# Multi-head latent attention gated by a position-assigned expert feed-forward layer

A Trainium2 kernel in raw Bass, and a series of changes to it. Each change is traced through the code, then its result is given.

`build` runs three phases in turn: `prepare` normalises the tokens and builds split weight products, `experts` computes the feed-forward values into `z_dram`, and `attend` does latent attention, gating and the residual. In `prepare` the sync engine loads one sample at a time into a half of `x_in`, the vector engine takes its statistics, gpsimd turns variances into `rstd`, and the vector engine writes `xn`. The tensor engine transposes `xn` into `bank[0]` and `bank[1]`; the scalar engine copies the high part to `xt_h`, the vector engine subtracts to get the low part `xt_l`, and both are stored to `xt_dram`. In this loop the order between engines comes from semaphores counted per sample, such as `s_xn`, `s_var`, `s_rstd`, `s_tr`, `s_hi` and `s_lo`, some of which start with credit for buffers that are free at first.

## The inputs

The reference program's inputs, by name, type and shape:

~~~text
L0_attn_hidden_states: float32 [8, 512, 256]
L0_attn_q_a_w: float32 [192, 256]
L0_attn_q_a_ln_w: float32 [192]
L0_attn_q_b_w: float32 [3072, 192]
L0_attn_kv_a_w: float32 [128, 256]
L0_attn_kv_a_ln_w: float32 [64]
L0_attn_kv_b_w: float32 [4096, 64]
L0_attn_o_w: float32 [256, 2048]
L0_ffn_w1: float32 [8, 256, 1024]
L0_ffn_b1: float32 [8, 1024]
L0_ffn_w2: float32 [8, 1024, 256]
L0_ffn_b2: float32 [8, 256]
~~~

## The kernel

This version passes the check below. Parts that the changes do not touch are left out, as marked.

~~~python
from contextlib import ExitStack
import numpy as np
import concourse.bass as bass
from concourse import mybir
FP32 = mybir.dt.float32
FP32R = mybir.dt.float32r
FP16 = mybir.dt.float16
BF16 = mybir.dt.bfloat16
ALU = mybir.AluOpType
ACT = mybir.ActivationFunctionType
P = 128
BATCH, SEQ, DIM = 8, 512, 256
TOKENS = BATCH * SEQ
HEADS, NOPE, ROPE, VDIM = 16, 128, 64, 128
QK = NOPE + ROPE
Q_LORA, KV_LORA = 192, 64
EXPERTS, FF = 8, 1024
CAP = SEQ // EXPERTS
LN_EPS, RMS_EPS = 1e-5, 1e-6
SCALE = QK ** -0.5
ROPE_THETA = 10000.0
TILES = SEQ // P
KD = DIM // P
GROUPS = 4
GH = HEADS // GROUPS
HW = KV_LORA + ROPE
GW = GH * HW
LATENT = Q_LORA + KV_LORA + ROPE
UNITS = HEADS * TILES
FT = FF // P
P_SCALE = 2.0 ** 12
C_SCALE = 2.0 ** 8
NEG = -3.0e38
def fp(ap):
    return ap.bitcast(FP32)
def build(nc, x, q_a_w, q_a_ln, q_b_w, kv_a_w, kv_a_ln, kv_b_w, o_w, w1, b1, w2, b2, cos_t, sin_t, out):
    z_dram = nc.dram_tensor("z_scratch", [TOKENS, DIM], FP32, kind="Internal").ap()
    xt_dram = nc.dram_tensor("xt_scratch", [P, 2, KD, TOKENS], FP32, kind="Internal").ap()
    ctx = ExitStack()
    with ctx:
        def sb(name, shape, dt=FP32, where=ctx):
            return where.enter_context(nc.sbuf_tensor(name, shape, dt))
        bank = [ctx.enter_context(nc.psum_tensor(f"bank{i}", [P, 512], FP32)) for i in range(8)]
        keep = dict(
            ident=sb("ident", [P, P]),
            ident_bf=sb("ident_bf", [P, P], BF16),
            mask=sb("mask", [P, SEQ]),
            minus_half=sb("minus_half", [P, TILES]),
            cos=sb("cos", [P, TILES, ROPE]),
            sin=sb("sin", [P, TILES, ROPE]),
            wa_h=sb("wa_h", [P, KD, LATENT], FP32R),
            wa_l=sb("wa_l", [P, KD, LATENT], FP32R),
            wq_h=sb("wq_h", [P, 2, HEADS * HW], FP32R),
            wq_l=sb("wq_l", [P, 2, HEADS * HW], FP32R),
# ... lines 55 to 58 left out
        with ExitStack() as two:
            xt_h = two.enter_context(nc.sbuf_tensor("xt_h", [P, KD, TOKENS], FP32R))
            xt_l = two.enter_context(nc.sbuf_tensor("xt_l", [P, KD, TOKENS], FP32R))
            with ExitStack() as own:
                prepare(nc, own, bank, keep, xt_h, xt_l, xt_dram, x, q_a_w, q_a_ln, q_b_w, kv_a_w, kv_a_ln,
                        kv_b_w, o_w, b1, cos_t, sin_t)
            with ExitStack() as own:
                experts(nc, own, bank, keep, xt_h, xt_l, z_dram, w1, w2, b2)
        with ExitStack() as own:
            attend(nc, own, bank, keep, xt_dram, z_dram, x, out)
def prepare(nc, own, bank, keep, xt_h, xt_l, xt_dram, x, q_a_w, q_a_ln, q_b_w, kv_a_w, kv_a_ln, kv_b_w, o_w,
            b1, cos_t, sin_t):
    def sb(name, shape, dt=FP32):
        return own.enter_context(nc.sbuf_tensor(name, shape, dt))
    def sem(name):
        return own.enter_context(nc.semaphore(name))
    ident, ident_bf, mask, minus_half = keep["ident"], keep["ident_bf"], keep["mask"], keep["minus_half"]
    x_in = sb("x_in", [P, 2 * TILES, DIM])
    xn = sb("xn", [P, TILES, DIM])
    stats = sb("stats", [P, TILES, 6])
    mean_var = sb("mean_var", [P, TILES, 2])
    rstd = sb("rstd", [P, TILES])
    wa_in = sb("wa_in", [P, 3, DIM])
    wqn = sb("wqn", [P, HEADS, 2 * P])
    wqr = sb("wqr", [ROPE, HEADS, 2 * P])
    wk = sb("wk", [P, HEADS, KV_LORA])
    wv = sb("wv", [P, HEADS, KV_LORA])
    wo_in = sb("wo_in", [P, KD, HEADS * VDIM])
    wot = sb("wot", [P, 2, 2, DIM])
    b1_in = sb("b1_in", [EXPERTS * FT, P])
    q_ln = sb("q_ln", [P, 2])
    kv_ln = sb("kv_ln", [P, KV_LORA])
    s_x = [sem("x_loaded_even"), sem("x_loaded_odd")]
    s_const = sem("constants_made")
    s_w = sem("weights_loaded")
    s_var = sem("variance_ready")
    s_eps = sem("eps_added")
    s_rstd = sem("rstd_ready")
    s_xn = sem("xn_ready")
    s_tr = sem("transposes_done")
    s_hi = sem("transpose_hi_copied")
    s_lo = sem("transpose_lo_copied")
    s_xt = sem("transposes_stored")
    s_dve = sem("statistics_ready")
    s_passed = sem("waits_passed")
    s_gain = sem("gains_applied")
    s_job = sem("weight_product_done")
    s_job_hi = sem("weight_hi_copied")
    s_job_free = sem("weight_bank_free")
    q_b_rows = q_b_w.rearrange("(h f) r -> f h r", f=QK)
    kv_b_rows = kv_b_w.rearrange("(h f) r -> f h r", f=NOPE + VDIM)
    jobs = [("down", k) for k in range(KD)] + [("bias", 0)]
    jobs += [("query", (g, i)) for g in range(GROUPS) for i in range(2)]
    jobs += [("o_transpose", 0)]
    for j in range(HEADS // 2):
        if j + 1 < HEADS // 2:
            jobs += [("o_transpose", j + 1)]
        jobs += [("output", j)]
    by_scalar = [kind in ("down", "query", "output") for kind, _ in jobs]
    def hi_copies(n):
        return sum(by_scalar[:n])
    with nc.Block() as block:
        @block.sync
        def _(sp):
            with sp.Fori(0, BATCH // 2) as i:
                for odd in range(2):
                    b = 2 * i + odd
                    sp.wait_ge(s_xn, TILES * (b + 1))
                    sp.dma_start(x_in[:, odd * TILES:(odd + 1) * TILES, :],
                                 x[bass.ds(b * SEQ, SEQ), :].rearrange("(t p) d -> p t d", p=P)).then_inc(s_x[odd], 16)
        @block.gpsimd
        def _(pool):
            pool.memset(ident[:], 0.0).then_inc(s_const, 1)
            pool.memset(ident_bf[:], 0.0).then_inc(s_const, 1)
            pool.memset(mask[:], 0.0).then_inc(s_const, 1)
            pool.memset(minus_half[:], -0.5).then_inc(s_const, 1)
            pool.wait_ge(s_const, 4)
            for m in (ident, ident_bf):
                pool.affine_select(out=m[:], in_=m[:], compare_op=ALU.not_equal, fill=1.0, base=0,
                                   pattern=[[-1, P]], channel_multiplier=1).then_inc(s_const, 1)
            pool.affine_select(out=mask[:, SEQ - P:], in_=mask[:, SEQ - P:], compare_op=ALU.is_ge, fill=NEG,
                               base=0, pattern=[[-1, P]], channel_multiplier=1).then_inc(s_const, 1)
            with pool.Fori(0, BATCH // 2) as i:
                for odd in range(2):
                    b = 2 * i + odd
                    pool.wait_ge(s_var, b + 1)
                    pool.sem_inc(s_passed, 1)
                    pool.tensor_scalar(rstd[:], mean_var[:, :, 1], LN_EPS, None, ALU.add).then_inc(s_eps, 1)
                    pool.wait_ge(s_eps, b + 1)
                    pool.tensor_tensor(rstd[:], rstd[:], minus_half[:, 0:TILES], ALU.pow).then_inc(s_rstd, 1)
        @block.scalar
        def _(act):
            for dst, src in (
                (wa_in[:, 0, :], q_a_w[0:P, :]),
                (wa_in[0:Q_LORA - P, 1, :], q_a_w[P:Q_LORA, :]),
                (wa_in[Q_LORA - P:P, 1, :], kv_a_w[0:KV_LORA, :]),
                (wa_in[0:ROPE, 2, :], kv_a_w[KV_LORA:KV_LORA + ROPE, :]),
                (b1_in[:, :], b1.rearrange("e (k p) -> (e k) p", p=P)),
                (q_ln[:, 0:1], q_a_ln[0:P].unsqueeze(1)),
                (q_ln[0:64, 1:2], q_a_ln[P:Q_LORA].unsqueeze(1)),
                (q_ln[64:P, 1:2], q_a_ln[P:Q_LORA].unsqueeze(1)),
                (kv_ln[:, :], kv_a_ln.unsqueeze(0).to_broadcast([P, KV_LORA])),
                (wqn[:, :, 0:Q_LORA], q_b_rows[0:NOPE]),
                (wqr[:, :, 0:Q_LORA], q_b_rows[NOPE:QK]),
                (wqn[:, :, Q_LORA:], q_b_rows[0:NOPE, :, P:Q_LORA]),
                (wqr[:, :, Q_LORA:], q_b_rows[NOPE:QK, :, P:Q_LORA]),
                (wk[:, :, :], kv_b_rows[0:NOPE]),
                (wv[:, :, :], kv_b_rows[NOPE:NOPE + VDIM]),
                (wo_in[:, :, :], o_w.rearrange("(t p) n -> p t n", p=P)),
                (keep["cos"][:, :, :], cos_t.rearrange("(t p) f -> p t f", p=P)),
                (keep["sin"][:, :, :], sin_t.rearrange("(t p) f -> p t f", p=P)),
            ):
                act.dma_start(dst, src).then_inc(s_w, 16)
            with act.Fori(0, BATCH // 2) as i:
                for odd in range(2):
                    b = 2 * i + odd
                    for k in range(KD):
                        act.wait_ge(s_tr, KD * b + k + 1)
                        act.copy(xt_h[:, k, bass.ds(b * SEQ, SEQ)], bank[k][:, :]).then_inc(s_hi, 1)
                    act.wait_ge(s_lo, KD * (b + 2))
                    act.wait_ge(s_hi, KD * (b + 1))
                    act.dma_start(xt_dram[:, 0, :, bass.ds(b * SEQ, SEQ)], fp(xt_h[:, :, bass.ds(b * SEQ, SEQ)])) \
                        .then_inc(s_xt, 16)
                    act.dma_start(xt_dram[:, 1, :, bass.ds(b * SEQ, SEQ)], fp(xt_l[:, :, bass.ds(b * SEQ, SEQ)])) \
                        .then_inc(s_xt, 16)
            act.wait_ge(s_gain, 2)
            for n, (kind, at) in enumerate(jobs):
                if not by_scalar[n]:
                    continue
                act.wait_ge(s_job, n + 1)
                ps = bank[4 + n % 4]
                if kind == "down":
                    ins = act.copy(keep["wa_h"][:, at, :], ps[:, 0:LATENT])
                elif kind == "query":
                    g, i = at
                    ins = act.activation(keep["wq_h"][:, i, g * GW:(g + 1) * GW], ps[:, :], ACT.Copy,
                                         scale=q_ln[:, i:i + 1])
                else:
                    ins = act.activation(keep["wo_h"][:, at, :], ps[:, 0:DIM], ACT.Copy,
                                         scale=1.0 / (P_SCALE * C_SCALE))
                ins.then_inc(s_job_hi, 1)
            act.wait_ge(s_xt, 32 * BATCH)
        @block.vector
        def _(dve):
            dve.sem_inc(s_xn, 2 * TILES)
            dve.sem_inc(s_lo, KD)
            dve.sem_inc(s_job_free, 4)
            with dve.Fori(0, BATCH // 2) as i:
                for odd in range(2):
                    b = 2 * i + odd
                    dve.wait_ge(s_x[odd], 16 * (i + 1))
                    for t in range(TILES):
                        ins = dve.bn_stats(stats[:, t, :], x_in[:, odd * TILES + t, :])
                    ins.then_inc(s_dve, 1)
                    dve.wait_ge(s_dve, b + 1)
                    dve.sem_inc(s_passed, 1)
                    for t in range(TILES):
                        ins = dve.bn_aggr(mean_var[:, t, :], stats[:, t, :])
                    ins.then_inc(s_var, 1)
                    dve.wait_ge(s_var, b + 1)
                    dve.wait_ge(s_rstd, b + 1)
                    for t in range(TILES):
                        dve.tensor_scalar(xn[:, t, :], x_in[:, odd * TILES + t, :],
                                          mean_var[:, t, 0:1], rstd[:, t:t + 1],
                                          ALU.subtract, ALU.mult).then_inc(s_xn, 1)
                    for k in range(KD):
                        dve.wait_ge(s_hi, KD * b + k + 1)
                        dve.tensor_tensor(xt_l[:, k, bass.ds(b * SEQ, SEQ)], bank[k][:, :],
                                          fp(xt_h[:, k, bass.ds(b * SEQ, SEQ)]), ALU.subtract).then_inc(s_lo, 1)
            dve.wait_ge(s_w, 16 * 18)
            for w in (wk, wv):
                dve.tensor_tensor(w[:, :, :], w[:, :, :],
                                  kv_ln[:, :].unsqueeze(1).to_broadcast([P, HEADS, KV_LORA]),
                                  ALU.mult).then_inc(s_gain, 1)
            for n, (kind, at) in enumerate(jobs):
                if by_scalar[n]:
                    dve.wait_ge(s_job_hi, hi_copies(n) + 1)
                else:
                    dve.wait_ge(s_job, n + 1)
                ps = bank[4 + n % 4]
                if kind == "down":
                    ins = dve.tensor_tensor(keep["wa_l"][:, at, :], ps[:, 0:LATENT], fp(keep["wa_h"][:, at, :]),
                                            ALU.subtract)
                elif kind == "bias":
                    ins = dve.tensor_copy(keep["b1t"][:, :], ps[:, 0:EXPERTS * FT])
                elif kind == "query":
                    g, i = at
                    cols = slice(g * GW, (g + 1) * GW)
                    ins = dve.scalar_tensor_tensor(keep["wq_l"][:, i, cols], ps[:, :], q_ln[:, i:i + 1],
                                                   fp(keep["wq_h"][:, i, cols]), ALU.mult, ALU.subtract)
                elif kind == "o_transpose":
                    ins = dve.tensor_copy(wot[:, at % 2, :, :], ps[:, :].rearrange("p (h n) -> p h n", h=2))
                else:
                    ins = dve.scalar_tensor_tensor(keep["wo_l"][:, at, :], ps[:, 0:DIM], 1.0 / (P_SCALE * C_SCALE),
                                                   fp(keep["wo_h"][:, at, :]), ALU.mult, ALU.subtract)
                ins.then_inc(s_job_free, 1)
        @block.tensor
        def _(pe):
            pe.wait_ge(s_const, 7)
            with pe.Fori(0, BATCH // 2) as i:
                for odd in range(2):
                    b = 2 * i + odd
                    pe.wait_ge(s_xn, 2 * TILES + TILES * (b + 1))
                    for k in range(KD):
                        pe.wait_ge(s_lo, KD * b + k + 1)
                        for t in range(TILES):
                            ins = pe.transpose(bank[k][:, t * P:(t + 1) * P], xn[:, t, k * P:(k + 1) * P], ident[:, :])
                        ins.then_inc(s_tr, 1)
            pe.wait_ge(s_gain, 2)
            for n, (kind, at) in enumerate(jobs):
                pe.wait_ge(s_job_free, n + 1)
                ps = bank[4 + n % 4]
                if kind == "down":
                    for i, rows in enumerate((P, P, ROPE)):
                        ins = pe.transpose(ps[:, i * P:i * P + rows], wa_in[0:rows, i, at * P:(at + 1) * P],
                                           ident[0:rows, 0:rows])
                elif kind == "bias":
                    ins = pe.transpose(ps[:, 0:EXPERTS * FT], b1_in[:, :], ident[0:EXPERTS * FT, 0:EXPERTS * FT])
                elif kind == "query":
                    g, i = at
                    for j in range(GH):
                        h = g * GH + j
                        rows = slice(i * P, (i + 1) * P)
                        pe.matmul(ps[:, j * HW:j * HW + KV_LORA], wqn[:, h, rows], wk[:, h, :], start=True, stop=True)
                        ins = pe.matmul(ps[:, j * HW + KV_LORA:(j + 1) * HW], wqr[:, h, rows], ident[0:ROPE, 0:ROPE],
                                        start=True, stop=True)
                elif kind == "o_transpose":
                    for hh in range(2):
                        for k in range(KD):
                            c = (2 * at + hh) * VDIM
                            ins = pe.transpose(ps[:, hh * DIM + k * P:hh * DIM + (k + 1) * P],
                                               wo_in[:, k, c:c + VDIM], ident[:, :])
                else:
                    pe.wait_ge(s_job_free, 4 + jobs.index(("o_transpose", at)) + 1)
                    for hh in range(2):
                        ins = pe.matmul(ps[hh * 64:hh * 64 + 64, 0:DIM], wv[:, 2 * at + hh, :],
                                        wot[:, at % 2, hh, :], start=True, stop=True)
                ins.then_inc(s_job, 1)
def experts(nc, own, bank, keep, xt_h, xt_l, z_dram, w1, w2, b2):
    def sb(name, shape, dt=FP32):
        return own.enter_context(nc.sbuf_tensor(name, shape, dt))
    def sem(name):
        return own.enter_context(nc.semaphore(name))
    w1_in = sb("w1_in", [P, KD, FF])
    w2_in = sb("w2_in", [P, FT, DIM])
    w1_h, w1_l = sb("w1_h", [P, KD, FF], FP32R), sb("w1_l", [P, KD, FF], FP32R)
    w2_h, w2_l = sb("w2_h", [P, FT, DIM], FP32R), sb("w2_l", [P, FT, DIM], FP32R)
    gelu = sb("gelu", [P, 2, CAP * BATCH])
    act_h = sb("act_h", [P, 4, CAP * BATCH], FP32R)
    act_l = sb("act_l", [P, 4, CAP * BATCH], FP32R)
    z = sb("z", [P, TILES, DIM])
    b2_all = sb("b2_all", [P, EXPERTS, DIM])
    up = bank[0:4]
    down = bank[4:8]
    LAG = 2
    s_w1 = sem("w1_loaded")
# ... lines 315 to 329 left out
    z_rows = z_dram.rearrange("(q o e c) d -> o c e q d", o=2, e=EXPERTS, c=CAP)
    with nc.Block() as block:
        @block.sync
        def _(sp):
            sp.dma_start(w1_in[:, :, :], w1_rows[:, 0]).then_inc(s_w1, 16)
            sp.dma_start(w2_in[:, :, :], w2_rows[:, 0]).then_inc(s_w2, 16)
            sp.dma_start(b2_all[:, :, :], b2.unsqueeze(0).to_broadcast([P, EXPERTS, DIM])).then_inc(s_b2, 16)
            sp.sem_inc(s_zst, 32)
            with sp.Fori(0, EXPERTS) as e:
                sp.wait_ge(s_w1s, FT * (e + 1))
                sp.dma_start(w1_in[:, :, :], w1_rows[:, bass.ds((e + 1) % EXPERTS, 1)]
                             .rearrange("p e k f -> p (e k) f")).then_inc(s_w1, 16)
                sp.wait_ge(s_w2s, FT * (e + 1))
                sp.dma_start(w2_in[:, :, :], w2_rows[:, bass.ds((e + 1) % EXPERTS, 1)]
                             .rearrange("p e k n -> p (e k) n")).then_inc(s_w2, 16)
                sp.wait_ge(s_z, TILES * (e + 2))
                for o in range(2):
                    sp.dma_start(z_rows[o][:, bass.ds(e, 1)].rearrange("c e q d -> c (e q) d"),
                                 z[o * CAP:(o + 1) * CAP, :, :]).then_inc(s_zst, 16)
            sp.wait_ge(s_w1, 16 * (EXPERTS + 1))
            sp.wait_ge(s_w2, 16 * (EXPERTS + 1))
            sp.wait_ge(s_zst, 32 * (EXPERTS + 1))
        def w1_tile(w, k):
            return w[:, :, k * P:(k + 1) * P]
        @block.scalar
        def _(act):
            def split_w1(loads, k):
                act.wait_ge(s_w1, 16 * loads)
                act.copy(w1_tile(w1_h, k), w1_tile(w1_in, k)).then_inc(s_w1h, 1)
            def split_w2(loads, k):
                act.wait_ge(s_w2, 16 * loads)
                act.copy(w2_h[:, k, :], w2_in[:, k, :]).then_inc(s_w2h, 1)
            act.sem_inc(s_gelu, 4)
            for k in range(FT):
                split_w1(1, k)
            for k in range(FT):
                split_w2(1, k)
            with act.Fori(0, EXPERTS) as e:
                for k in range(FT + LAG + 1):
                    if k < FT:
                        act.wait_ge(s_up, FT * e + k + 1)
                        act.wait_ge(s_act, FT * e + k + 1)
                        act.activation(gelu[:, k % 2, :], up[k % 4][:, :], ACT.Gelu,
                                       bias=keep["b1t"][:, bass.ds(e * FT + k, 1)]).then_inc(s_gelu, 1)
                        split_w1(e + 2, k)
                    if k > LAG:
                        act.wait_ge(s_down, 4 + FT * e + k - LAG)
                        split_w2(e + 2, k - LAG - 1)
        @block.vector
        def _(dve):
            def split_w1(done, k):
                dve.wait_ge(s_w1h, done + k + 1)
                dve.tensor_tensor(w1_tile(w1_l, k), w1_tile(w1_in, k), fp(w1_tile(w1_h, k)),
                                  ALU.subtract).then_inc(s_w1s, 1)
            def split_w2(done, k):
                dve.wait_ge(s_w2h, done + k + 1)
                dve.tensor_tensor(w2_l[:, k, :], w2_in[:, k, :], fp(w2_h[:, k, :]),
                                  ALU.subtract).then_inc(s_w2s, 1)
            dve.sem_inc(s_act, 2)
            dve.sem_inc(s_z, TILES)
            for k in range(FT):
                split_w1(0, k)
            for k in range(FT):
                split_w2(0, k)
            dve.wait_ge(s_b2, 16)
            with dve.Fori(0, EXPERTS) as e:
                for k in range(FT + LAG + 1):
                    if k < FT:
                        dve.wait_ge(s_gelu, 4 + FT * e + k + 1)
                        dve.wait_ge(s_down, FT * e + k + 1)
                        dve.tensor_copy(act_h[:, k % 4, :], gelu[:, k % 2, :]).then_inc(s_act_h, 1)
                        dve.wait_ge(s_act_h, FT * e + k + 1)
                        dve.tensor_tensor(act_l[:, k % 4, :], gelu[:, k % 2, :], fp(act_h[:, k % 4, :]),
                                          ALU.subtract).then_inc(s_act, 1)
                        split_w1(FT * (e + 1), k)
                    if k > LAG:
                        split_w2(FT * (e + 1), k - LAG - 1)
                dve.wait_ge(s_down, 4 + FT * (e + 1))
                dve.wait_ge(s_zst, 32 * (e + 1))
                for t in range(TILES):
                    dve.tensor_tensor(z[:, t:t + 1, :], down[t][:, 0:DIM].unsqueeze(1),
                                      b2_all[:, bass.ds(e, 1), :], ALU.add).then_inc(s_z, 1)
        @block.tensor
        def _(pe):
            pe.sem_inc(s_down, 4)
            x_h = xt_h[:, :, :].rearrange("p k (b s) -> p k b s", s=SEQ)
            x_l = xt_l[:, :, :].rearrange("p k (b s) -> p k b s", s=SEQ)
            with pe.Fori(0, EXPERTS) as e:
                for k in range(FT + LAG):
                    if k < FT:
                        pe.wait_ge(s_w1s, FT * e + k + 1)
                        pe.wait_ge(s_gelu, FT * e + k + 1)
                        ps = up[k % 4][:, :].rearrange("p (b c) -> p b c", c=CAP)
                        n = 0
                        for d in range(KD):
                            for w, xx in ((w1_h, x_h), (w1_l, x_h), (w1_h, x_l)):
                                ins = pe.matmul(ps, w[:, d, k * P:(k + 1) * P], xx[:, d, :, bass.ds(e * CAP, CAP)],
                                                start=(n == 0), stop=(n == 3 * KD - 1))
                                n += 1
                        ins.then_inc(s_up, 1)
                    if k >= LAG:
                        j = k - LAG
                        pe.wait_ge(s_act, 2 + FT * e + j + 1)
                        pe.wait_ge(s_w2s, FT * e + j + 1)
                        if j == 0:
                            pe.wait_ge(s_z, TILES * (e + 1))
                        for t in range(TILES):
                            cols = slice(t * P, (t + 1) * P)
                            n = 0
                            for a, w in ((act_h, w2_h), (act_h, w2_l), (act_l, w2_h)):
                                ins = pe.matmul(down[t][:, 0:DIM], a[:, j % 4, cols], w[:, j, :],
                                                start=(j == 0 and n == 0), stop=(j == FT - 1 and n == 2))
                                n += 1
                        ins.then_inc(s_down, 1)
def attend(nc, own, bank, keep, xt_dram, z_dram, x, out):
    def sb(name, shape, dt=FP32):
        return own.enter_context(nc.sbuf_tensor(name, shape, dt))
    def sem(name):
        return own.enter_context(nc.semaphore(name))
    ident, mask, cos, sin = keep["ident"], keep["mask"], keep["cos"], keep["sin"]
    xs = sb("xs", [P, 2, KD, SEQ], FP32R)
    squares = sb("squares", [P, 2, Q_LORA + KV_LORA])
    mean_sq = sb("mean_sq", [P, 2, 2])
# ... lines 453 to 455 left out
    turn = sb("turn", [P, 2, 2, ROPE])
    qlt_h = sb("qlt_h", [P, 2, SEQ], FP32R)
    qlt_l = sb("qlt_l", [P, SEQ], FP32R)
    keyt_h = sb("keyt_h", [P, 2, SEQ], FP32R)
    keyt_l = sb("keyt_l", [P, 2, SEQ], FP32R)
    lat = sb("lat", [P, 2 * TILES, 2, KV_LORA], FP16)
    q_tok = sb("q_tok", [P, TILES, GH, HW])
    q_turn = sb("q_turn", [P, 2, GH, ROPE])
    qt_h = sb("qt_h", [P, 2, GH, SEQ], FP32R)
    qt_l = sb("qt_l", [P, 2, GH, SEQ], FP32R)
    scores = sb("scores", [P, 2, SEQ])
    neg_max = sb("neg_max", [P, 2])
    probs = sb("probs", [P, 4, SEQ])
    sums = sb("sums", [P, 2, TILES])
    inv_sums = sb("inv_sums", [P, 2, TILES])
    pt_h = sb("pt_h", [P, 2, TILES, P], FP16)
    pt_l = sb("pt_l", [P, 2, TILES, P], FP16)
    mixed2 = sb("mixed2", [P, TILES, 2, KV_LORA])
    mixed = sb("mixed", [P, TILES, HEADS * KV_LORA])
    mt_h = sb("mt_h", [P, 2, HEADS // 2, P], FP32R)
    mt_l = sb("mt_l", [P, 2, HEADS // 2, P], FP32R)
    x_res = sb("x_res", [P, TILES, DIM])
    gate = sb("gate", [P, TILES, DIM])
    tanh = sb("tanh", [P, TILES, DIM])
    result = sb("result", [P, TILES, DIM])
    score_bank, turned_bank, mix_bank, work_bank = bank[0:2], bank[2:4], bank[4:6], bank[6:8]
    s_xs = sem("tokens_loaded")
    s_res = sem("residual_and_gate_loaded")
    s_tanh = sem("tanh_ready")
    s_result = sem("result_ready")
    s_stored = sem("result_stored")
    s_scores = sem("score_bank_ready")
    s_scores_free = sem("score_bank_free")
    s_probs = sem("probs_ready")
    s_turned = sem("probs_transposed")
    s_pt_h = sem("probs_hi_copied")
    s_pt = sem("probs_split")
    s_mix = sem("mix_step_done")
    s_inv = sem("inverse_sums_ready")
    s_mix_free = sem("mix_bank_free")
    s_mixed = sem("head_mixed")
    s_work = sem("work_bank_ready")
    s_work_hi = sem("work_bank_copied_by_scalar")
    s_work_free = sem("work_bank_free")
    s_eps = sem("rms_eps_added")
    s_rms = sem("rms_ready")
    s_keys = sem("latents_normed")
    s_split = sem("latents_hi_made")
    s_qtok = sem("queries_turned")
    s_passed = sem("waits_passed")
    NEXT = [("latent", 0), ("latent", 1), ("flip", 0), ("latent", 2), ("flip", 1), ("latent", 3), ("flip", 2),
            ("flip", 3)] + [("query", (0, t)) for t in range(TILES)] + [("queryT", (0, j)) for j in range(GH)]
# ... lines 508 to 518 left out
    QUERIES_AT = {at: n for n, kind, at in beside.values() if kind == "queryT"} | {(0, j): j - GH for j in range(GH)}
    OUT_JOBS = n
    JOBS = OUT_JOBS + 2 * TILES
    FIRST = len(NEXT)
    STEPS = UNITS + 4
    BANKS = UNITS + TILES
    assert JOBS % 2 == 0 and FIRST % 2 == 0 and BANKS % 2 == 0
    def keys_of(u):
        return (u % TILES + 1) * P
    with nc.Block() as block:
        @block.sync
        def _(sp):
            sp.sem_inc(s_stored, 16)
            for part in range(2):
                sp.dma_start(fp(xs[:, part, :, :]), xt_dram[:, part, :, 0:SEQ]).then_inc(s_xs, 16)
            with sp.Fori(0, BATCH) as b:
                rows = bass.ds(b * SEQ, SEQ)
                sp.wait_ge(s_result, TILES * (b + 1))
                sp.dma_start(x_res[:, :, :], x[rows, :].rearrange("(t p) d -> p t d", p=P)).then_inc(s_res, 16)
                sp.dma_start(gate[:, :, :], z_dram[rows, :].rearrange("(t p) d -> p t d", p=P)).then_inc(s_res, 16)
                sp.wait_ge(s_work, JOBS * b + NEXT.index(("latent", TILES - 1)) + 1)
                for part in range(2):
                    sp.dma_start(fp(xs[:, part, :, :]), xt_dram[:, part, :, bass.ds((b + 1) % BATCH * SEQ, SEQ)]) \
                        .then_inc(s_xs, 16)
                sp.wait_ge(s_result, TILES * (b + 2))
                sp.dma_start(out[rows, :].rearrange("(t p) d -> p t d", p=P), result[:, :, :]).then_inc(s_stored, 16)
            sp.wait_ge(s_xs, 32 * (BATCH + 1))
            sp.wait_ge(s_stored, 16 * (BATCH + 1))
        @block.gpsimd
        def _(pool):
            def latent(job, done, t):
                pool.wait_ge(s_work_hi, job + 1)
                pool.sem_inc(s_passed, 1)
                pool.tensor_scalar(rms[:, t % 2, :], mean_sq[:, t % 2, :], RMS_EPS, None, ALU.add).then_inc(s_eps, 1)
                pool.wait_ge(s_eps, done + t + 1)
                pool.tensor_tensor(rms[:, t % 2, :], rms[:, t % 2, :], keep["minus_half"][:, 0:2],
                                   ALU.pow).then_inc(s_rms, 1)
            for n, (kind, at) in enumerate(NEXT):
                if kind == "latent":
                    latent(n, 0, at)
            with pool.Fori(0, BATCH) as b:
                for s in sorted(beside):
                    n, kind, at = beside[s]
                    if kind == "latent":
                        latent(FIRST + JOBS * b + n, TILES * (b + 1), at)
        @block.scalar
        def _(act):
            def take(index, n, kind, at, par):
                act.wait_ge(s_work, index + 1)
                ps = work_bank[n % 2]
                if kind == "latent":
                    act.activation(squares[:, at % 2, 0:Q_LORA], ps[:, 0:Q_LORA], ACT.Square,
                                   scale=float(Q_LORA) ** -0.5, accum_out=mean_sq[:, at % 2, 0:1])
                    ins = act.activation(squares[:, at % 2, Q_LORA:], ps[:, Q_LORA:Q_LORA + KV_LORA], ACT.Square,
                                         scale=float(KV_LORA) ** -0.5, accum_out=mean_sq[:, at % 2, 1:2])
                elif kind == "flip":
                    cols = slice(at * P, (at + 1) * P)
                    act.copy(qlt_h[:, :, cols], ps[:, 0:2 * P].rearrange("p (a c) -> p a c", a=2))
                    ins = act.copy(keyt_h[:, bass.ds(par, 1), cols], ps[:, 2 * P:3 * P].unsqueeze(1))
                elif kind == "query":
                    g, t = at
                    ins = act.copy(q_tok[:, t, :, 0:KV_LORA],
                                   ps[:, :].rearrange("p (h f) -> p h f", h=GH)[:, :, 0:KV_LORA])
                elif kind == "queryT":
                    g, j = at
                    ins = act.copy(qt_h[:, g % 2, j, :], ps[:, :])
                else:
                    t, half = at
                    ins = act.copy(mt_h[:, t % 2, 4 * half:4 * half + 4, :],
                                   ps[:, :].rearrange("p (j c) -> p j c", c=P))
                ins.then_inc(s_work_hi, 1)
            act.sem_inc(s_probs, 2)
            for n, (kind, at) in enumerate(NEXT):
                take(n, n, kind, at, 0)
            with act.Fori(0, BATCH) as b:
                for s in range(STEPS):
                    u = s - 2
                    if 0 <= u < UNITS:
                        act.wait_ge(s_turned, 4 + UNITS * b + u + 1)
                        act.wait_ge(s_mix, UNITS * b + u + 1)
                        m = u % TILES + 1
                        act.activation(pt_h[:, u % 2, 0:m, :],
                                       turned_bank[u % 2][:, 0:m * P].rearrange("p (m c) -> p m c", c=P),
                                       ACT.Copy, scale=P_SCALE).then_inc(s_pt_h, 1)
                    if s < UNITS:
                        act.wait_ge(s_scores_free, 2 + BANKS * b + s + 1)
                        act.wait_ge(s_turned, UNITS * b + s + 1)
                        act.activation(probs[:, s % 4, 0:keys_of(s)], scores[:, s % 2, 0:keys_of(s)], ACT.Exp,
                                       scale=-1.0, bias=neg_max[:, s % 2:s % 2 + 1],
                                       accum_out=sums[:, s // TILES % 2, s % TILES:s % TILES + 1]) \
                            .then_inc(s_probs, 1)
                    if s in beside:
                        n, kind, at = beside[s]
                        take(FIRST + JOBS * b + n, n, kind, at, (b + 1) % 2)
                    if s == 20:
                        act.wait_ge(s_res, 32 * (b + 1))
                        act.activation(tanh[:, :, :], gate[:, :, :], ACT.Tanh, scale=0.5).then_inc(s_tanh, 1)
                for t in range(TILES):
                    for half in range(2):
                        n = OUT_JOBS + 2 * t + half
                        take(FIRST + JOBS * b + n, n, "mixedT", (t, half), None)
        @block.vector
        def _(dve):
# ... lines 622 to 634 left out
            def take(index, n, kind, at, par, lat_done, q_done):
                ps = work_bank[n % 2]
                if kind == "latent":
# ... lines 638 to 647 left out
                    dve.tensor_tensor(keys[:, t % 2, KV_LORA:], turn[:, t % 2, 0, :], turn[:, t % 2, 1, :],
                                      ALU.add).then_inc(s_keys, 1)
                    row = bass.ds(par * TILES + t, 1)
                    src = keys[:, t % 2, 0:KV_LORA].unsqueeze(1)
                    dve.tensor_scalar(lat[:, row, 0, :], src, C_SCALE, None, ALU.mult).then_inc(s_split, 1)
                    dve.wait_ge(s_split, 1 + lat_done + t + 1)
                    dve.scalar_tensor_tensor(lat[:, row, 1, :], src, C_SCALE, lat[:, row, 0, :], ALU.mult,
# ... lines 655 to 664 left out
                elif kind == "query":
# ... lines 666 to 670 left out
                    dve.tensor_tensor(q_tok[:, t, :, KV_LORA:], q_turn[:, 0], q_turn[:, 1],
                                      ALU.add).then_inc(s_qtok, 1)
                    return
                elif kind == "queryT":
# ... lines 675 to 687 left out
            with dve.Fori(0, BATCH) as b:
                queries = [0]
                def beside_step(s):
                    if s in beside:
                        n, kind, at = beside[s]
                        take(FIRST + JOBS * b + n, n, kind, at, (b + 1) % 2, TILES * (b + 1),
                             TILES * GROUPS * b + TILES * (s // 16 + 1))
                for s in range(STEPS):
                    if s < UNITS:
                        N = keys_of(s)
# ... lines 698 to 707 left out
                    if 0 <= u < UNITS:
                        m = u % TILES + 1
                        dve.wait_ge(s_pt_h, UNITS * b + u + 1)
                        dve.scalar_tensor_tensor(pt_l[:, u % 2, 0:m, :],
                                                 turned_bank[u % 2][:, 0:m * P].rearrange("p (m c) -> p m c", c=P),
                                                 P_SCALE, pt_h[:, u % 2, 0:m, :], ALU.mult,
                                                 ALU.subtract).then_inc(s_pt, 1)
                    if s % TILES == 1 and s >= 5:
                        h = (s - 5) // TILES
                        dve.wait_ge(s_probs, 2 + UNITS * b + TILES * (h + 1))
                        dve.reciprocal(inv_sums[:, h % 2, :], sums[:, h % 2, :]).then_inc(s_inv, 1)
                    if s % TILES == 3 and s >= 7:
# ... lines 720 to 723 left out
                        dve.tensor_tensor(mixed2[:, :, :, :],
                                          mix_bank[h % 2][:, :].rearrange("p (t a c) -> p t a c", a=2, c=KV_LORA),
                                          inv_sums[:, h % 2, :].unsqueeze(2).unsqueeze(3)
                                          .to_broadcast([P, TILES, 2, KV_LORA]), ALU.mult).then_inc(s_mix_free, 1)
                        dve.wait_ge(s_mix_free, 2 + HEADS * b + h + 1)
                        dve.tensor_tensor(mixed[:, :, h * KV_LORA:(h + 1) * KV_LORA], mixed2[:, :, 0, :],
                                          mixed2[:, :, 1, :], ALU.add).then_inc(s_mixed, 1)
                    if s == 24:
                        dve.wait_ge(s_tanh, b + 1)
                        dve.scalar_tensor_tensor(gate[:, :, :], tanh[:, :, :], 1.0, gate[:, :, :], ALU.add, ALU.mult)
                def output(t):
                    dve.wait_ge(s_scores, BANKS * b + UNITS + t + 1)
                    if t == 0:
                        dve.wait_ge(s_stored, 16 * (b + 1))
                    dve.tensor_tensor(result[:, t, :], score_bank[t % 2][:, 0:DIM], gate[:, t, :],
                                      ALU.mult).then_inc(s_scores_free, 1)
                    dve.wait_ge(s_scores_free, 2 + BANKS * b + UNITS + t + 1)
                    dve.scalar_tensor_tensor(result[:, t, :], result[:, t, :], 0.5, x_res[:, t, :], ALU.mult,
                                             ALU.add).then_inc(s_result, 1)
                for t in range(TILES):
                    for half in range(2):
# ... lines 745 to 750 left out
        def _(pe):
            def three(ps, parts):
                n = 0
                for (a_h, a_l), (w_h, w_l) in parts:
                    for a, w in ((a_h, w_h), (a_h, w_l), (a_l, w_h)):
                        ins = pe.matmul(ps, a, w, start=(n == 0), stop=(n == 3 * len(parts) - 1))
                        n += 1
                return ins
# ... lines 759 to 798 left out
            with pe.Fori(0, BATCH) as b:
                for s in range(STEPS):
                    if s < UNITS:
# ... lines 802 to 806 left out
                        N = max(keys_of(s), 2 * P)
# ... lines 808 to 837 left out
                def project(t):
                    pe.wait_ge(s_work_free, 2 + FIRST + JOBS * b + OUT_JOBS + 2 * t + 2)
                    pe.wait_ge(s_scores_free, BANKS * b + UNITS + t + 1)
                    three(score_bank[t % 2][:, 0:DIM],
                          [((mt_h[:, t % 2, j, :], mt_l[:, t % 2, j, :]), (keep["wo_h"][:, j, :], keep["wo_l"][:, j, :]))
                           for j in range(HEADS // 2)]).then_inc(s_scores, 1)
# ... lines 844 to 850 left out
_INS = ["L0_attn_hidden_states", "L0_attn_q_a_w", "L0_attn_q_a_ln_w", "L0_attn_q_b_w", "L0_attn_kv_a_w",
        "L0_attn_kv_a_ln_w", "L0_attn_kv_b_w", "L0_attn_o_w", "L0_ffn_w1", "L0_ffn_b1", "L0_ffn_w2", "L0_ffn_b2"]
def rope_tables():
    f32 = np.float32
    inv_freq = f32(1.0) / f32(ROPE_THETA) ** (np.arange(0, ROPE, 2, dtype=f32) / f32(ROPE))
    angle = np.outer(np.arange(SEQ, dtype=f32), inv_freq.astype(f32)).astype(f32)
    cos, sin = np.cos(angle), np.sin(angle)
    return (np.concatenate([cos, cos], axis=-1).astype(f32), np.concatenate([-sin, sin], axis=-1).astype(f32))
def kernel(**inputs):
# ... lines 860 to 865 left out
    args = [nc.dram_tensor(f"in_{n}", a.shape, mybir.dt.from_np(a.dtype), kind="ExternalInput").ap()
            for n, a in arrays.items()]
    out = nc.dram_tensor("out", (TOKENS, DIM), FP32, kind="ExternalOutput").ap()
# ... lines 869 to 872 left out
~~~

## The check

Each version is built for the chip and then run in the instruction-level simulator with its race detector on. The run must end, and the outputs must be finite and agree with the reference within bounds. A version can fail by a data race (a PSUM bank conflict among them), a semaphore race, a deadlock, NaN or inf, wrong values, a read of memory that it has not written, or a refusal by the build. The simulator fills memory that was never written with NaN and refuses most reads of bytes that still belong to an earlier tile.

## Change 1, to the kernel above

This one passes the check and is taken as given; a later change starts from it.

~~~diff
--- before.py
+++ after.py
@@ -138,14 +138,12 @@
                                    pattern=[[-1, P]], channel_multiplier=1).then_inc(s_const, 1)
             pool.affine_select(out=mask[:, SEQ - P:], in_=mask[:, SEQ - P:], compare_op=ALU.is_ge, fill=NEG,
                                base=0, pattern=[[-1, P]], channel_multiplier=1).then_inc(s_const, 1)
-            with pool.Fori(0, BATCH // 2) as i:
-                for odd in range(2):
-                    b = 2 * i + odd
-                    pool.wait_ge(s_var, b + 1)
-                    pool.sem_inc(s_passed, 1)
-                    pool.tensor_scalar(rstd[:], mean_var[:, :, 1], LN_EPS, None, ALU.add).then_inc(s_eps, 1)
-                    pool.wait_ge(s_eps, b + 1)
-                    pool.tensor_tensor(rstd[:], rstd[:], minus_half[:, 0:TILES], ALU.pow).then_inc(s_rstd, 1)
+            with pool.Fori(0, BATCH) as b:
+                pool.wait_ge(s_var, b + 1)
+                pool.sem_inc(s_passed, 1)
+                pool.tensor_scalar(rstd[:], mean_var[:, :, 1], LN_EPS, None, ALU.add).then_inc(s_eps, 1)
+                pool.wait_ge(s_eps, b + 1)
+                pool.tensor_tensor(rstd[:], rstd[:], minus_half[:, 0:TILES], ALU.pow).then_inc(s_rstd, 1)
         @block.scalar
         def _(act):
             for dst, src in (
~~~

## Change 2, on top of change 1

~~~diff
--- before.py
+++ after.py
@@ -140,7 +140,6 @@
                                base=0, pattern=[[-1, P]], channel_multiplier=1).then_inc(s_const, 1)
             with pool.Fori(0, BATCH) as b:
                 pool.wait_ge(s_var, b + 1)
-                pool.sem_inc(s_passed, 1)
                 pool.tensor_scalar(rstd[:], mean_var[:, :, 1], LN_EPS, None, ALU.add).then_inc(s_eps, 1)
                 pool.wait_ge(s_eps, b + 1)
                 pool.tensor_tensor(rstd[:], rstd[:], minus_half[:, 0:TILES], ALU.pow).then_inc(s_rstd, 1)
@@ -167,18 +166,16 @@
                 (keep["sin"][:, :, :], sin_t.rearrange("(t p) f -> p t f", p=P)),
             ):
                 act.dma_start(dst, src).then_inc(s_w, 16)
-            with act.Fori(0, BATCH // 2) as i:
-                for odd in range(2):
-                    b = 2 * i + odd
-                    for k in range(KD):
-                        act.wait_ge(s_tr, KD * b + k + 1)
-                        act.copy(xt_h[:, k, bass.ds(b * SEQ, SEQ)], bank[k][:, :]).then_inc(s_hi, 1)
-                    act.wait_ge(s_lo, KD * (b + 2))
-                    act.wait_ge(s_hi, KD * (b + 1))
-                    act.dma_start(xt_dram[:, 0, :, bass.ds(b * SEQ, SEQ)], fp(xt_h[:, :, bass.ds(b * SEQ, SEQ)])) \
-                        .then_inc(s_xt, 16)
-                    act.dma_start(xt_dram[:, 1, :, bass.ds(b * SEQ, SEQ)], fp(xt_l[:, :, bass.ds(b * SEQ, SEQ)])) \
-                        .then_inc(s_xt, 16)
+            with act.Fori(0, BATCH) as b:
+                for k in range(KD):
+                    act.wait_ge(s_tr, KD * b + k + 1)
+                    act.copy(xt_h[:, k, bass.ds(b * SEQ, SEQ)], bank[k][:, :]).then_inc(s_hi, 1)
+                act.wait_ge(s_lo, KD * (b + 2))
+                act.wait_ge(s_hi, KD * (b + 1))
+                act.dma_start(xt_dram[:, 0, :, bass.ds(b * SEQ, SEQ)], fp(xt_h[:, :, bass.ds(b * SEQ, SEQ)])) \
+                    .then_inc(s_xt, 16)
+                act.dma_start(xt_dram[:, 1, :, bass.ds(b * SEQ, SEQ)], fp(xt_l[:, :, bass.ds(b * SEQ, SEQ)])) \
+                    .then_inc(s_xt, 16)
             act.wait_ge(s_gain, 2)
             for n, (kind, at) in enumerate(jobs):
                 if not by_scalar[n]:
~~~

The scalar loop that copies `xt_h` and stores to `xt_dram` becomes one pass per sample, and gpsimd's `s_passed` increment goes. Two things are to be checked: whether gpsimd's wait on `s_var` alone orders its reads of `mean_var` and its writes of `rstd` against the vector engine, and whether `s_tr`, `s_lo` and `s_hi` cover each sample's copies before its two stores.

The vector engine raises `s_var` to b + 1 with the fourth `bn_aggr` of sample b, on a strict FIFO queue, then waits at `dve.wait_ge(s_rstd, b + 1)`. gpsimd reads `mean_var` after `pool.wait_ge(s_var, b + 1)` and raises `s_rstd` only with the `pow`, behind `pool.wait_ge(s_eps, b + 1)`. Four `dve.tensor_scalar` then read `rstd`; their increments of `s_xn` gate the transposes, `s_tr` gates the copies, and the vector engine awaits `s_hi` before its next sample. The value b + 2 on `s_var` thus follows every read of the old `rstd`, so on gpsimd's side that wait is enough for both buffers, while the vector engine's wait on `s_rstd` orders its own reads of `rstd` and its next writes of `mean_var`.

`s_tr` gains one after the last of four transposes, which complete in program order, so the copy waiting for 2b + k + 1 reads a finished `bank[k]`. `s_lo` starts at 2 and gains 2 per sample, so `KD * (b + 2)` = 2b + 4 means both subtractions into `xt_l` are done. `act.wait_ge(s_hi, KD * (b + 1))` covers both copies into `xt_h`. The two stores read finished columns.

Verdict: it passes the check.

Result: the version passed the check.

## Change 3, on top of change 2

~~~diff
--- before.py
+++ after.py
@@ -88,7 +88,7 @@
     b1_in = sb("b1_in", [EXPERTS * FT, P])
     q_ln = sb("q_ln", [P, 2])
     kv_ln = sb("kv_ln", [P, KV_LORA])
-    s_x = [sem("x_loaded_even"), sem("x_loaded_odd")]
+    s_x = sem("x_loaded")
     s_const = sem("constants_made")
     s_w = sem("weights_loaded")
     s_var = sem("variance_ready")
@@ -120,12 +120,10 @@
     with nc.Block() as block:
         @block.sync
         def _(sp):
-            with sp.Fori(0, BATCH // 2) as i:
-                for odd in range(2):
-                    b = 2 * i + odd
-                    sp.wait_ge(s_xn, TILES * (b + 1))
-                    sp.dma_start(x_in[:, odd * TILES:(odd + 1) * TILES, :],
-                                 x[bass.ds(b * SEQ, SEQ), :].rearrange("(t p) d -> p t d", p=P)).then_inc(s_x[odd], 16)
+            with sp.Fori(0, BATCH) as b:
+                sp.wait_ge(s_xn, TILES * (b + 1))
+                sp.dma_start(x_in[:, bass.ds((b % 2) * TILES, TILES), :],
+                             x[bass.ds(b * SEQ, SEQ), :].rearrange("(t p) d -> p t d", p=P)).then_inc(s_x, 16)
         @block.gpsimd
         def _(pool):
             pool.memset(ident[:], 0.0).then_inc(s_const, 1)
@@ -140,6 +138,7 @@
                                base=0, pattern=[[-1, P]], channel_multiplier=1).then_inc(s_const, 1)
             with pool.Fori(0, BATCH) as b:
                 pool.wait_ge(s_var, b + 1)
+                pool.sem_inc(s_passed, 1)
                 pool.tensor_scalar(rstd[:], mean_var[:, :, 1], LN_EPS, None, ALU.add).then_inc(s_eps, 1)
                 pool.wait_ge(s_eps, b + 1)
                 pool.tensor_tensor(rstd[:], rstd[:], minus_half[:, 0:TILES], ALU.pow).then_inc(s_rstd, 1)
@@ -198,28 +197,26 @@
             dve.sem_inc(s_xn, 2 * TILES)
             dve.sem_inc(s_lo, KD)
             dve.sem_inc(s_job_free, 4)
-            with dve.Fori(0, BATCH // 2) as i:
-                for odd in range(2):
-                    b = 2 * i + odd
-                    dve.wait_ge(s_x[odd], 16 * (i + 1))
-                    for t in range(TILES):
-                        ins = dve.bn_stats(stats[:, t, :], x_in[:, odd * TILES + t, :])
-                    ins.then_inc(s_dve, 1)
-                    dve.wait_ge(s_dve, b + 1)
-                    dve.sem_inc(s_passed, 1)
-                    for t in range(TILES):
-                        ins = dve.bn_aggr(mean_var[:, t, :], stats[:, t, :])
-                    ins.then_inc(s_var, 1)
-                    dve.wait_ge(s_var, b + 1)
-                    dve.wait_ge(s_rstd, b + 1)
-                    for t in range(TILES):
-                        dve.tensor_scalar(xn[:, t, :], x_in[:, odd * TILES + t, :],
-                                          mean_var[:, t, 0:1], rstd[:, t:t + 1],
-                                          ALU.subtract, ALU.mult).then_inc(s_xn, 1)
-                    for k in range(KD):
-                        dve.wait_ge(s_hi, KD * b + k + 1)
-                        dve.tensor_tensor(xt_l[:, k, bass.ds(b * SEQ, SEQ)], bank[k][:, :],
-                                          fp(xt_h[:, k, bass.ds(b * SEQ, SEQ)]), ALU.subtract).then_inc(s_lo, 1)
+            with dve.Fori(0, BATCH) as b:
+                dve.wait_ge(s_x, 16 * (b + 1))
+                for t in range(TILES):
+                    ins = dve.bn_stats(stats[:, t, :], x_in[:, bass.ds((b % 2) * TILES + t, 1), :])
+                ins.then_inc(s_dve, 1)
+                dve.wait_ge(s_dve, b + 1)
+                dve.sem_inc(s_passed, 1)
+                for t in range(TILES):
+                    ins = dve.bn_aggr(mean_var[:, t, :], stats[:, t, :])
+                ins.then_inc(s_var, 1)
+                dve.wait_ge(s_var, b + 1)
+                dve.wait_ge(s_rstd, b + 1)
+                for t in range(TILES):
+                    dve.tensor_scalar(xn[:, t:t + 1, :], x_in[:, bass.ds((b % 2) * TILES + t, 1), :],
+                                      mean_var[:, t, 0:1], rstd[:, t:t + 1],
+                                      ALU.subtract, ALU.mult).then_inc(s_xn, 1)
+                for k in range(KD):
+                    dve.wait_ge(s_hi, KD * b + k + 1)
+                    dve.tensor_tensor(xt_l[:, k, bass.ds(b * SEQ, SEQ)], bank[k][:, :],
+                                      fp(xt_h[:, k, bass.ds(b * SEQ, SEQ)]), ALU.subtract).then_inc(s_lo, 1)
             dve.wait_ge(s_w, 16 * 18)
             for w in (wk, wv):
                 dve.tensor_tensor(w[:, :, :], w[:, :, :],
@@ -250,15 +247,13 @@
         @block.tensor
         def _(pe):
             pe.wait_ge(s_const, 7)
-            with pe.Fori(0, BATCH // 2) as i:
-                for odd in range(2):
-                    b = 2 * i + odd
-                    pe.wait_ge(s_xn, 2 * TILES + TILES * (b + 1))
-                    for k in range(KD):
-                        pe.wait_ge(s_lo, KD * b + k + 1)
-                        for t in range(TILES):
-                            ins = pe.transpose(bank[k][:, t * P:(t + 1) * P], xn[:, t, k * P:(k + 1) * P], ident[:, :])
-                        ins.then_inc(s_tr, 1)
+            with pe.Fori(0, BATCH) as b:
+                pe.wait_ge(s_xn, 2 * TILES + TILES * (b + 1))
+                for k in range(KD):
+                    pe.wait_ge(s_lo, KD * b + k + 1)
+                    for t in range(TILES):
+                        ins = pe.transpose(bank[k][:, t * P:(t + 1) * P], xn[:, t, k * P:(k + 1) * P], ident[:, :])
+                    ins.then_inc(s_tr, 1)
             pe.wait_ge(s_gain, 2)
             for n, (kind, at) in enumerate(jobs):
                 pe.wait_ge(s_job_free, n + 1)
~~~

The sync, vector and tensor loops in `prepare` become one pass per sample, one `s_x` replaces the even and odd semaphores, and gpsimd's `s_passed` increment returns. Two things are to be checked: whether the `bass.ds` slices of `x_in` name the same half in load and reads, and whether `s_x` at `16 * (b + 1)` means that all of sample `b` has landed.

The load writes `x_in[:, bass.ds((b % 2) * TILES, TILES), :]`, slots 0 to 3 for even b and 4 to 7 for odd b. `bn_stats` and `tensor_scalar` read slot `(b % 2) * TILES + t` with t from 0 to 3. Both sides name the same half.

`dve.sem_inc(s_xn, 2 * TILES)` puts `s_xn` at 8 at the start. The sync engine waits for 4 before load 0 and for 8 before load 1, so both can be issued with no sample read, and both count into `s_x`. The Trainium skill's page "DMA: Bandwidth & Descriptors" says that up to 16 DMA engines finish independently, each adding one, and that two transfers in flight on one semaphore can fill each other's count.

Fifteen increments from load 0 and one from load 1 make 16. `dve.wait_ge(s_x, 16 * (b + 1))` at b = 0 then passes while one engine's share of sample 0 is still missing, and `bn_stats` reads partitions of `x_in` that have not landed. The wait does not prove the sample complete, on a chip either.

Verdict: it fails with a semaphore race.

Result: the version failed with a semaphore race.

~~~text
SemaphoreRace: DVE (I-5572) waits for semaphore $100 x_loaded >= 16, which can be met by SP (I-78) (incremented it to 16) and also by SP (I-78) (incremented it to 32): on hardware the wait may pass after either.
~~~

## Change 4, on top of change 2

~~~diff
--- before.py
+++ after.py
@@ -88,7 +88,7 @@
     b1_in = sb("b1_in", [EXPERTS * FT, P])
     q_ln = sb("q_ln", [P, 2])
     kv_ln = sb("kv_ln", [P, KV_LORA])
-    s_x = [sem("x_loaded_even"), sem("x_loaded_odd")]
+    s_x = sem("x_loaded")
     s_const = sem("constants_made")
     s_w = sem("weights_loaded")
     s_var = sem("variance_ready")
@@ -120,12 +120,10 @@
     with nc.Block() as block:
         @block.sync
         def _(sp):
-            with sp.Fori(0, BATCH // 2) as i:
-                for odd in range(2):
-                    b = 2 * i + odd
-                    sp.wait_ge(s_xn, TILES * (b + 1))
-                    sp.dma_start(x_in[:, odd * TILES:(odd + 1) * TILES, :],
-                                 x[bass.ds(b * SEQ, SEQ), :].rearrange("(t p) d -> p t d", p=P)).then_inc(s_x[odd], 16)
+            with sp.Fori(0, BATCH) as b:
+                sp.wait_ge(s_xn, TILES * (b + 1))
+                sp.dma_start(x_in[:, bass.ds((b % 2) * TILES, TILES), :],
+                             x[bass.ds(b * SEQ, SEQ), :].rearrange("(t p) d -> p t d", p=P)).then_inc(s_x, 16)
         @block.gpsimd
         def _(pool):
             pool.memset(ident[:], 0.0).then_inc(s_const, 1)
@@ -138,11 +136,14 @@
                                    pattern=[[-1, P]], channel_multiplier=1).then_inc(s_const, 1)
             pool.affine_select(out=mask[:, SEQ - P:], in_=mask[:, SEQ - P:], compare_op=ALU.is_ge, fill=NEG,
                                base=0, pattern=[[-1, P]], channel_multiplier=1).then_inc(s_const, 1)
-            with pool.Fori(0, BATCH) as b:
-                pool.wait_ge(s_var, b + 1)
-                pool.tensor_scalar(rstd[:], mean_var[:, :, 1], LN_EPS, None, ALU.add).then_inc(s_eps, 1)
-                pool.wait_ge(s_eps, b + 1)
-                pool.tensor_tensor(rstd[:], rstd[:], minus_half[:, 0:TILES], ALU.pow).then_inc(s_rstd, 1)
+            with pool.Fori(0, BATCH // 2) as i:
+                for odd in range(2):
+                    b = 2 * i + odd
+                    pool.wait_ge(s_var, b + 1)
+                    pool.sem_inc(s_passed, 1)
+                    pool.tensor_scalar(rstd[:], mean_var[:, :, 1], LN_EPS, None, ALU.add).then_inc(s_eps, 1)
+                    pool.wait_ge(s_eps, b + 1)
+                    pool.tensor_tensor(rstd[:], rstd[:], minus_half[:, 0:TILES], ALU.pow).then_inc(s_rstd, 1)
         @block.scalar
         def _(act):
             for dst, src in (
@@ -198,28 +199,26 @@
             dve.sem_inc(s_xn, 2 * TILES)
             dve.sem_inc(s_lo, KD)
             dve.sem_inc(s_job_free, 4)
-            with dve.Fori(0, BATCH // 2) as i:
-                for odd in range(2):
-                    b = 2 * i + odd
-                    dve.wait_ge(s_x[odd], 16 * (i + 1))
-                    for t in range(TILES):
-                        ins = dve.bn_stats(stats[:, t, :], x_in[:, odd * TILES + t, :])
-                    ins.then_inc(s_dve, 1)
-                    dve.wait_ge(s_dve, b + 1)
-                    dve.sem_inc(s_passed, 1)
-                    for t in range(TILES):
-                        ins = dve.bn_aggr(mean_var[:, t, :], stats[:, t, :])
-                    ins.then_inc(s_var, 1)
-                    dve.wait_ge(s_var, b + 1)
-                    dve.wait_ge(s_rstd, b + 1)
-                    for t in range(TILES):
-                        dve.tensor_scalar(xn[:, t, :], x_in[:, odd * TILES + t, :],
-                                          mean_var[:, t, 0:1], rstd[:, t:t + 1],
-                                          ALU.subtract, ALU.mult).then_inc(s_xn, 1)
-                    for k in range(KD):
-                        dve.wait_ge(s_hi, KD * b + k + 1)
-                        dve.tensor_tensor(xt_l[:, k, bass.ds(b * SEQ, SEQ)], bank[k][:, :],
-                                          fp(xt_h[:, k, bass.ds(b * SEQ, SEQ)]), ALU.subtract).then_inc(s_lo, 1)
+            with dve.Fori(0, BATCH) as b:
+                dve.wait_ge(s_x, 16 * (b + 1))
+                for t in range(TILES):
+                    ins = dve.bn_stats(stats[:, t, :], x_in[:, bass.ds((b % 2) * TILES + t, 1), :])
+                ins.then_inc(s_dve, 1)
+                dve.wait_ge(s_dve, b + 1)
+                dve.sem_inc(s_passed, 1)
+                for t in range(TILES):
+                    ins = dve.bn_aggr(mean_var[:, t, :], stats[:, t, :])
+                ins.then_inc(s_var, 1)
+                dve.wait_ge(s_var, b + 1)
+                dve.wait_ge(s_rstd, b + 1)
+                for t in range(TILES):
+                    dve.tensor_scalar(xn[:, t:t + 1, :], x_in[:, bass.ds((b % 2) * TILES + t, 1), :],
+                                      mean_var[:, t, 0:1], rstd[:, t:t + 1],
+                                      ALU.subtract, ALU.mult).then_inc(s_xn, 1)
+                for k in range(KD):
+                    dve.wait_ge(s_hi, KD * b + k + 1)
+                    dve.tensor_tensor(xt_l[:, k, bass.ds(b * SEQ, SEQ)], bank[k][:, :],
+                                      fp(xt_h[:, k, bass.ds(b * SEQ, SEQ)]), ALU.subtract).then_inc(s_lo, 1)
             dve.wait_ge(s_w, 16 * 18)
             for w in (wk, wv):
                 dve.tensor_tensor(w[:, :, :], w[:, :, :],
~~~

The sync and vector loops in `prepare` become one pass per sample with a single `s_x`, while gpsimd's loop returns to pairs with its `s_passed` increment. Two things are to be checked: whether the vector engine's wait on `s_x` proves sample `b` complete in its half of `x_in`, and whether the paired gpsimd loop matches the vector loop's counts on `s_var` and `s_rstd`.

`s_xn` begins at 8 through `dve.sem_inc(s_xn, 2 * TILES)`. `sp.wait_ge(s_xn, TILES * (b + 1))` asks for 4 at b = 0 and 8 at b = 1, so the loads into slots 0 to 3 and 4 to 7 of `x_in` can both be issued before any sample is normalised. Both add to the single `s_x`. By the Trainium skill's DMA page, a transfer's 16 is a sum of separate increments from engines that finish independently, and a second transfer on the same semaphore can supply some of them.

At b = 0 `dve.wait_ge(s_x, 16 * (b + 1))` asks for 16, which 14 increments from load 0 and 2 from load 1 provide. Two engines' shares of sample 0 are then absent when `bn_stats` reads them, so the wait proves nothing about which sample landed.

The paired gpsimd loop gives b the values 0 to 7 in order. It answers each of the eight `s_var` increments with one `s_rstd` increment, so those counts match. The fault is the shared `s_x`, and a chip could read stale rows too.

Verdict: it fails with a semaphore race.

Result: the version failed with a semaphore race.

~~~text
SemaphoreRace: DVE (I-5606) waits for semaphore $100 x_loaded >= 16, which can be met by SP (I-78) (incremented it to 16) and also by SP (I-78) (incremented it to 32): on hardware the wait may pass after either.
~~~
